# A change to a kernel

A Trainium2 kernel in Tile. Each change is traced through the code before it is run; then its result is given, and at the end why.

## The inputs

The reference program's inputs, by name, type and shape:

~~~text
x: float32 [384, 1024]
src: int32 [6528]
dst: int32 [6528]
edge_type_5: int32 [6528]
L0_gnn_edge_type_weights: float32 [4]
L0_gnn_wq: float32 [1024, 1024]
L0_gnn_bq: float32 [1024]
L0_gnn_wk: float32 [1024, 1024]
L0_gnn_bk: float32 [1024]
L0_gnn_wv: float32 [1024, 1024]
L0_gnn_bv: float32 [1024]
L0_gnn_wiq: float32 [1024, 1024]
L0_gnn_biq: float32 [1024]
L0_gnn_wik: float32 [1024, 1024]
L0_gnn_bik: float32 [1024]
L0_gnn_wiv: float32 [1024, 1024]
L0_gnn_biv: float32 [1024]
L0_gnn_wo: float32 [1024, 1024]
L0_gnn_bo: float32 [1024]
~~~

## The kernel

This version passes the check below.

~~~python
from contextlib import ExitStack
import concourse.bass as bass
import concourse.tile as tile
from concourse import mybir
from concourse.masks import make_identity
from concourse._compat import with_exitstack
F32 = mybir.dt.float32
F32R = mybir.dt.float32r
I32 = mybir.dt.int32
F16 = mybir.dt.float16
PSC = 32768.0
BF16 = mybir.dt.bfloat16
AF = mybir.ActivationFunctionType
OP = mybir.AluOpType
AX = mybir.AxisListType
N, D, NT, KT, NP = 384, 1024, 3, 8, 8
E = 6528
EC = E // 128
CELLS = N * N
EPS = 1e-5
@with_exitstack
def gnn_kernel(ctx: ExitStack, tc: tile.TileContext, x, edges, erows, etw, wq, wk, wv, wiq, wik, wiv, wo,
               bcol, bo, out):
    nc = tc.nc
    const = ctx.enter_context(tc.tile_pool(name="const", bufs=1))
    big = ctx.enter_context(tc.tile_pool(name="big", bufs=1))
    wpool = ctx.enter_context(tc.tile_pool(name="wpool", bufs=4))
    work = ctx.enter_context(tc.tile_pool(name="work", bufs=2))
    psum = ctx.enter_context(tc.tile_pool(name="psum", bufs=2, space=bass.MemoryType.PSUM))
    dram = ctx.enter_context(tc.tile_pool(name="dram", bufs=1, space=bass.MemoryType.DRAM))
    ctx.enter_context(tc.manual_schedule())
    EB = 6
    NTAB, RNG = 3, EC // 3
    JI = [0, 1, 3, 5, 8, 11, 14, RNG]
    DETECTS = (0, 3, 6, 2, 2, 2, 4, 4, 4, 2, 2, 2, 2, 2, 2, 2)
    ACT, DVE, POOL, SP = nc.scalar, nc.vector, nc.gpsimd, nc.sync
    def bank(tag):
        return psum.tile([128, 512], F32, tag=tag, name=tag, bufs={"g": 3, "a": 1, "s": 4}[tag])
    def home(tag, dtype=F32, n=KT * N):
        return big.tile([128, n], dtype, tag=tag, name=tag)
    chunks = [(n, m) for n in ("v", "q", "k") for m in range(8)]
    chunks += [("iv", j) for j in range(8)]
    for p in range(8):
        chunks += [("iq", p), ("ik", p)]
    chunks += [("o", k) for k in range(8)]
    NCH = len(chunks)
    W = {"v": wv, "q": wq, "k": wk, "iq": wiq, "ik": wik, "iv": wiv, "o": wo}
    units = [[0], [1], [2], [3], [4, 5], [6, 7]] + [[c, c + 1] for c in range(8, 32, 2)]
    unit_of = {c: i for i, u in enumerate(units) for c in u}
    WO = NCH - 8
    raw, whl = {}, {}
    def load(w):
        if w < NCH:
            n, m = chunks[w]
            raw[w] = wpool.tile([128, D], F32, tag="raw", name="raw", bufs=8)
            SP.dma_start(raw[w], W[n][m])
    cols = const.tile([128, 200], F32, name="cols")
    ncol = [0]
    def col(n=1):
        c = ncol[0]
        ncol[0] += n
        return cols[:, c:c + n]
    l1 = const.tile([128, 56], F32, name="l1")
    l1h = l1.bitcast(BF16).rearrange("p (c two) -> p c two", two=2)[:, :, 1]
    t_u, u_u, e_u, pw = col(18), col(18), col(18), col(4)
    u_g = {n: col() for n in ("iq", "ik", "o")}
    t_g = {n: col() for n in ("iq", "ik", "o")}
    def wscale(w):
        n = chunks[w][0]
        if n in u_g:
            return u_g[n]
        return u_u[:, unit_of[w]:unit_of[w] + 1]
    def planes_of(w):
        t = wpool.tile([128, 2, D], F16, tag="whl", name="whl", bufs=8)
        whl[w] = t[:, 0, :], t[:, 1, :]
    def hi(w, eng=None, c=slice(0, D)):
        if w < NCH:
            if w not in whl:
                planes_of(w)
            if eng is None:
                ACT.activation(whl[w][0][:, c], raw[w][:, c], AF.Copy, scale=wscale(w))
            else:
                eng.tensor_scalar(whl[w][0][:, c], raw[w][:, c], wscale(w), None, op0=OP.mult)
    def lo(w, eng=None, c=slice(0, D)):
        if w < NCH:
            (eng or DVE).scalar_tensor_tensor(whl[w][1][:, c], raw[w][:, c], wscale(w), whl[w][0][:, c],
                                              op0=OP.mult, op1=OP.subtract)
    def own_sum(c):
        planes_of(c)
        ACT.activation(whl[c][1].bitcast(BF16), raw[c], AF.Abs, accum_out=l1[:, c:c + 1])
    def pow2(dst, src, floor):
        DVE.tensor_scalar(dst.bitcast(I32), src.bitcast(I32), 0x7F800000, None, op0=OP.bitwise_and)
        DVE.tensor_scalar(dst, dst, floor, 2.0 ** -14, op0=OP.max, op1=OP.mult)
    def bound_mm(i):
        ps = bank("s")
        for j, c in enumerate(units[i]):
            nc.tensor.matmul(ps[:, 0:1], ones.to_broadcast([128, 128]), l1h[:, c:c + 1],
                             start=(j == 0), stop=(j == len(units[i]) - 1))
        return ps
    def bound_scale(i, ps):
        t, u, e = (a[:, i:i + 1] for a in (t_u, u_u, e_u))
        pow2(t, ps[:, 0:1], 1.0e-30)
        DVE.reciprocal(u, t)
        DVE.tensor_scalar(e, t, 2.0 ** -10, None, op0=OP.mult)
    scans = [(n, m) for n in ("iq", "ik", "o") for m in range(8)]
    sbuf = {}
    def scan_load(i):
        if 0 <= i < 24:
            n, m = scans[i]
            sbuf[i] = wpool.tile([128, D], F32, tag="scan", name="scan", bufs=3)
            SP.dma_start(sbuf[i], W[n][m])
    def scan_sum(i):
        if 0 <= i < 24:
            t = sbuf.pop(i)
            ACT.activation(t, t, AF.Abs, accum_out=l1[:, 32 + i:33 + i])
    xall = home("F", n=NT * D)
    xt = [xall[:, t * D:(t + 1) * D] for t in range(NT)]
    xna = home("D", n=NT * D)
    xn = [xna[:, t * D:(t + 1) * D] for t in range(NT)]
    ert = work.tile([128, N], F32, tag="e", name="er", bufs=EB)
    er = ert[:, :2 * EC].bitcast(I32)
    bc = const.tile([128, 48], F32, name="bc")
    ew = const.tile([128, 4], F32, name="ew")
    ed = const.tile([128, 3 * EC], I32, name="ed")
    SP.dma_start(xt[0], x[0:128, :])
    load(0)
    SP.dma_start(xt[1], x[128:256, :])
    SP.dma_start(xt[2], x[256:384, :])
    SP.dma_start(er, erows)
    load(1)
    SP.dma_start(ed, edges)
    SP.dma_start(bc, bcol)
    SP.dma_start(ew, etw.partition_broadcast(128))
    for c in range(2, 7):
        load(c)
    ident = const.tile([128, 128], F32, name="ident")
    make_identity(nc, ident)
    upper = const.tile([128, 128], F32, name="upper")
    epsc, sq, dump, onec = (col() for _ in range(4))
    w8 = col(12)
    ones = onec.bitcast(BF16)[:, 0:1]
    EPSC = 2.0 ** -22
    DVE.memset(epsc, EPS * EPSC)
    ACT.activation(sq, epsc, AF.Sqrt)
    edge = const.tile([128, 4, EC], F32, name="edge")
    key, cnt, val = (edge[:, c, :] for c in range(3))
    idx = edge[:, 3, :].bitcast(I32)
    tmpe = ed.bitcast(F32).rearrange("p (a c) -> p a c", a=3)
    tabs = [dram.tile([CELLS + 128, 1], F32, name=f"tab{g}") for g in range(NTAB)]
    ma = const.tile([128, NT, N], F32, name="ma")
    krow = dram.tile([EC, 128], F32, name="krow")
    zero = work.tile([128, N], F32, tag="e", name="zero", bufs=EB)
    mbt = {}
    def mask_consts():
        POOL.memset(ones, 1.0)
        POOL.memset(upper, 1.0)
        POOL.affine_select(upper, upper, pattern=[[1, 128]], compare_op=OP.is_gt, fill=0.0, base=0,
                           channel_multiplier=-1)
        POOL.iota(dump.bitcast(I32), pattern=[[0, 1]], base=CELLS, channel_multiplier=1)
        POOL.tensor_copy(w8[:, 8:9], dump.bitcast(I32))
        POOL.memset(zero, 0.0)
    def mask_fill():
        POOL.memset(ma, -3.0e38)
        for j in range(NT):
            POOL.tensor_scalar(ma[:, j, j * 128:(j + 1) * 128], ident, 3.0e38, -3.0e38, op0=OP.mult, op1=OP.add)
    def table_clear(g):
        SP.dma_start(tabs[g][:CELLS, :].rearrange("(j p m) o -> p j (m o)", p=128, m=N),
                     zero[:, None, :].to_broadcast([128, NT, N]))
    def mask_keys():
        POOL.tensor_copy(ed.bitcast(F32), ed)
        POOL.tensor_scalar(tmpe[:, 0, :], tmpe[:, 0, :], float(N), None, op0=OP.mult)
        POOL.tensor_tensor(key, tmpe[:, 0, :], tmpe[:, 1, :], OP.add)
    def softplus_a():
        DVE.tensor_scalar(w8[:, 0:4], ew, 0.0, None, op0=OP.max)
        DVE.scalar_tensor_tensor(w8[:, 4:8], ew, -1.0, ew, op0=OP.mult, op1=OP.min)
    def softplus_b():
        ACT.activation(w8[:, 4:8], w8[:, 4:8], AF.Exp)
        ACT.activation(w8[:, 4:8], w8[:, 4:8], AF.Ln, bias=1.0)
        ACT.activation(sq, epsc, AF.Exp)
    def softplus_c():
        DVE.tensor_tensor(w8[:, 4:8], w8[:, 4:8], w8[:, 0:4], OP.add)
        DVE.tensor_scalar(w8[:, 4:8], w8[:, 4:8], 8.0, 1.0e-37, op0=OP.mult, op1=OP.max)
    def mask_values():
        t, ty = tmpe[:, 0, :], tmpe[:, 2, :]
        POOL.tensor_scalar(val, ty, 0.0, w8[:, 7:8], op0=OP.is_equal, op1=OP.mult)
        for i in range(4):
            POOL.tensor_scalar(t, ty, float(i + 1), w8[:, 4 + i:5 + i], op0=OP.is_equal, op1=OP.mult)
            POOL.tensor_tensor(val, val, t, OP.add)
    krt = work.tile([128, N], F32, tag="e", name="kr", bufs=EB)
    kf = ert[:, :2 * EC]
    def key_rows():
        POOL.tensor_copy(kf, er)
        POOL.tensor_scalar(kf[:, :EC], kf[:, :EC], float(N), None, op0=OP.mult)
        POOL.tensor_tensor(krt[:, :EC], kf[:, :EC], kf[:, EC:], OP.add)
        SP.dma_start(krow.rearrange("c j -> (c j)").rearrange("(p e) -> p e", p=128), krt[:, :EC])
    rows = {}
    PA = 6
    sc_order = [r * RNG + j for j in range(RNG) for r in range(NTAB)]
    def parts(g):
        return [(r * RNG + g * PA, min(r * RNG + (g + 1) * PA, (r + 1) * RNG)) for r in range(NTAB)]
    krv = {}
    def key_load(g, s):
        if s == 0:
            krv[g] = work.tile([128, 2 * NT * N], F32, tag="pt", name="rows")
        c0, c1 = parts(g)[s]
        dst = krv[g][:, s * PA * 128:(s * PA + c1 - c0) * 128]
        for c in range(c0, c1):
            rows[c] = krv[g][:, (s * PA + c - c0) * 128:(s * PA + c - c0 + 1) * 128]
        SP.dma_start(dst, krow[c0:c1, :].rearrange("c j -> (c j)").partition_broadcast(128))
    def mask_base():
        for j in range(NT):
            d = work.tile([128, N], F32, tag="e", name="d", bufs=EB)
            POOL.tensor_tensor(d[:, :128], ident, w8[:, 7:8].to_broadcast([128, 128]), OP.mult)
            blk = ma[:, j, j * 128:(j + 1) * 128]
            POOL.tensor_tensor(blk, blk, d[:, :128], OP.add)
    def mask_detect(c):
        jk = work.tile([128, 128], BF16, tag="junk", name="junk", bufs=2)
        DVE.scalar_tensor_tensor(jk, rows[c], key[:, c:c + 1], upper,
                                 op0=OP.is_equal, op1=OP.mult, accum_out=cnt[:, c:c + 1])
    def mask_index(j0, j1):
        k, n, i, t0 = (a.rearrange("p (r j) -> p r j", r=NTAB)[:, :, j0:j1] for a in (key, cnt, idx, tmpe[:, 0, :]))
        DVE.scalar_tensor_tensor(t0, n, 2.0 * CELLS, k, op0=OP.mult, op1=OP.add)
        DVE.tensor_scalar(i, t0, w8[:, 8:9], None, op0=OP.min)
    nde, nsc = [0], [0]
    def detects(n):
        for i in range(nde[0], min(EC, nde[0] + n)):
            mask_detect(sc_order[i])
            if i + 1 == NTAB * JI[1]:
                mask_index(JI.pop(0), JI[0])
            nde[0] = i + 1
    def scatters(n):
        for i in range(nsc[0], min(EC, nsc[0] + n)):
            c = sc_order[i]
            POOL.indirect_dma_start(out=tabs[c // RNG],
                                    out_offset=bass.IndirectOffsetOnAxis(ap=idx[:, c:c + 1], axis=0),
                                    in_=val[:, c:c + 1], in_offset=None)
            nsc[0] = i + 1
    def mask_load(g):
        assert nsc[0] == EC
        if g % 2 == 0:
            mbt["t"] = work.tile([128, 2, NT, N], F32, tag="pt", name="mbs")
        mbt[g] = mbt["t"][:, g % 2, :, :]
        POOL.dma_start(mbt[g], tabs[g][:CELLS, :].rearrange("(j p m) o -> p j (m o)", p=128, m=N))
    def mask_select(g):
        DVE.copy_predicated(ma, mbt[g].bitcast(I32), mbt[g])
    hT = home("A", F16, 2 * KT * N).rearrange("p (a k n) -> p a k n", a=2, k=KT)
    lnt = work.tile([128, N], F32, tag="e", name="lnt", bufs=EB)
    lps = {}
    def lcol(t, i, n=1):
        return lnt[:, 24 * t + i:24 * t + i + n]
    def ln_stats(t):
        st = lnt[:, 80 + 12 * t:92 + 12 * t]
        for h in range(2):
            DVE.bn_stats(st[:, 6 * h:6 * h + 6], xt[t][:, h * 512:(h + 1) * 512])
        DVE.bn_aggr(lcol(t, 0, 2), st.rearrange("p (a b) -> p a b", a=2))
    def ln_root(t):
        ACT.activation(lcol(t, 2), lcol(t, 1), AF.Sqrt, bias=epsc, scale=EPSC)
        ACT.activation(lcol(t, 3), lcol(t, 1), AF.Identity, bias=epsc, scale=EPSC)
    def ln_rstd(t):
        root, vq, inv, rstd = (lcol(t, i) for i in (2, 3, 4, 5))
        DVE.reciprocal(inv, root)
        DVE.scalar_tensor_tensor(root, vq, inv, root, op0=OP.mult, op1=OP.add)
        DVE.reciprocal(rstd, root)
        DVE.tensor_scalar(lcol(t, 6), lcol(t, 0), rstd, -1.0, op0=OP.mult, op1=OP.mult)
    def ln_norm(t, c0, c1, eng):
        src, dst = xt[t][:, c0:c1], xn[t][:, c0:c1]
        if eng is ACT:
            ACT.activation(dst, src, AF.Identity, bias=lcol(t, 6), scale=lcol(t, 5))
        else:
            eng.tensor_scalar(dst, src, lcol(t, 0), lcol(t, 5), op0=OP.subtract, op1=OP.mult)
    def ln_turn(t, half):
        ps = lps[t, half] = bank("s" if t < 2 else "ga"[half])
        for j in range(4):
            k = half * 4 + j
            nc.tensor.transpose(ps[:, j * 128:(j + 1) * 128], xn[t][:, k * 128:(k + 1) * 128], ident)
    def hblk(t, half, s):
        return hT[:, s, half * 4:half * 4 + 4, t * 128:(t + 1) * 128]
    def ln_hi(t, half, eng=ACT):
        ps = lps[t, half].rearrange("p (k n) -> p k n", k=4)
        if eng is ACT:
            ACT.activation(hblk(t, half, 0), ps, AF.Relu)
        else:
            eng.tensor_scalar(hblk(t, half, 0), ps, 0.0, None, op0=OP.max)
    def ln_lo(t, half):
        DVE.scalar_tensor_tensor(hblk(t, half, 1), lps[t, half].rearrange("p (k n) -> p k n", k=4), 0.0,
                                 hblk(t, half, 0), op0=OP.max, op1=OP.subtract)
    def warm(n):
        for i in range(n):
            ps = bank("g")
            nc.tensor.transpose(ps[:, :128], ident, ident)
    mask_consts()
    warm(20)
    ln_stats(0)
    ln_root(0)
    ln_rstd(0)
    ln_norm(0, 0, 512, DVE)
    ln_norm(0, 512, D, POOL)
    own_sum(0)
    ln_turn(0, 0)
    ln_turn(0, 1)
    ln_stats(1)
    ln_root(1)
    b0 = bound_mm(0)
    ln_rstd(1)
    ln_norm(1, 0, 512, ACT)
    ln_norm(1, 512, D, POOL)
    ln_hi(0, 0)
    bound_scale(0, b0)
    ln_hi(0, 1)
    ln_stats(2)
    ln_root(2)
    ln_turn(1, 0)
    ln_turn(1, 1)
    hi(0, DVE, slice(0, 512))
    hi(0, DVE, slice(512, D))
    ln_rstd(2)
    ln_norm(2, 0, 512, DVE)
    ln_norm(2, 512, D, ACT)
    ln_hi(1, 0)
    ln_hi(1, 1)
    own_sum(1)
    key_rows()
    for s in range(NTAB):
        key_load(0, s)
    ln_turn(2, 0)
    ln_turn(2, 1)
    lo(0, c=slice(0, 512))
    lo(0, c=slice(512, D))
    ln_hi(2, 0, DVE)
    ln_hi(2, 1)
    ln_lo(0, 0)
    ln_lo(1, 0)
    ln_lo(0, 1)
    ln_lo(1, 1)
    ln_lo(2, 0)
    ln_lo(2, 1)
    b1 = bound_mm(1)
    bound_scale(1, b1)
    hi(1)
    lo(1)
    softplus_a()
    softplus_b()
    mask_keys()
    def mm3(ps, lhi, llo, rhi, rlo, first, last):
        nc.tensor.matmul(ps, lhi, rhi, start=first, stop=False)
        nc.tensor.matmul(ps, lhi, rlo, start=False, stop=False)
        nc.tensor.matmul(ps, llo, rhi, start=False, stop=last)
    def colmm(ps, w, src, k):
        h, l = whl[w]
        mm3(ps[:, :N], h[:, k * 128:(k + 1) * 128], l[:, k * 128:(k + 1) * 128],
            src[:, 0, k, :], src[:, 1, k, :], k == 0, k == KT - 1)
    vkF = home("B").rearrange("p (k n) -> p k n", k=KT)
    vT = home("C", F16, 2 * KT * N).rearrange("p (a k n) -> p a k n", a=2, k=KT)
    qT = home("E", F16, 2 * KT * N).rearrange("p (a k n) -> p a k n", a=2, k=KT)
    fl = {"v": vkF, "k": vkF}
    pl = {"v": vT, "q": qT}
    BI = {"q": 0, "k": 1, "v": 2, "iq": 3, "ik": 4, "iv": 5}
    amax = {n: col(8) for n in "vqk"}
    top = {n: col() for n in "vqk"}
    t_x, u_x, B_x, a_x = ({n: col() for n in "vqk"} for _ in range(4))
    bsum = col(3)
    smx8 = col(8)
    ba = {"q": col(8), "k": col(8)}
    t_A, u_A, t_out, nscale, cc, smx = (col() for _ in range(6))
    sA, bA = col(8), col(8)
    def bias(n):
        return bc[:, BI[n] * 8:BI[n] * 8 + 8]
    def evict(n, m, w, ps):
        ACT.activation(fl[n][:, m, :], ps[:, :N], AF.Identity, bias=bias(n)[:, m:m + 1],
                       scale=e_u[:, unit_of[w]:unit_of[w] + 1])
    def absmax(n, m):
        (DVE if (n, m) in AMX else POOL).tensor_reduce(amax[n][:, m:m + 1], fl[n][:, m, :], axis=AX.X, op=OP.max, apply_absolute_value=True)
    AMX = {(n, m) for n in "vqk" for m in range(8)}
    def x_top(n):
        DVE.tensor_reduce(top[n], amax[n], axis=AX.X, op=OP.max)
    def x_turn(n):
        ps = bank("s")
        nc.tensor.transpose(ps[:, :128], top[n].to_broadcast([128, 128]), ident)
        return ps
    def x_scale(n, ps):
        DVE.tensor_reduce(top[n], ps[:, :128], axis=AX.X, op=OP.max)
        pow2(t_x[n], top[n], 1.0e-3)
        DVE.reciprocal(u_x[n], t_x[n])
    def x_hi(n, k):
        DVE.tensor_scalar(pl[n][:, 0, k, :], fl[n][:, k, :], u_x[n], None, op0=OP.mult)
    def x_lo(n, k):
        DVE.scalar_tensor_tensor(pl[n][:, 1, k, :], fl[n][:, k, :], u_x[n], pl[n][:, 0, k, :],
                                 op0=OP.mult, op1=OP.subtract)
    def bias_sums():
        for i, n in enumerate(("iq", "ik", "iv")):
            ACT.activation(smx8, bias(n), AF.Abs, accum_out=bsum[:, i:i + 1])
    def bias_mm():
        ps = bank("s")
        nc.tensor.matmul(ps[:, 0:3], ones.to_broadcast([128, 128]),
                         bsum.bitcast(BF16).rearrange("p (c two) -> p c two", two=2)[:, :, 1], start=True, stop=True)
        DVE.tensor_copy(bsum, ps[:, 0:3])
    def g_mm(n):
        i = 32 + 8 * ("iq", "ik", "o").index(n)
        ps = bank("s")
        nc.tensor.matmul(ps[:, 0:8], ones.to_broadcast([128, 128]), l1h[:, i:i + 8], start=True, stop=True)
        return ps
    def g_scale(n, ps):
        DVE.tensor_reduce(smx, ps[:, 0:8], axis=AX.X, op=OP.max)
        if n != "o":
            i = "qk".index(n[1])
            DVE.tensor_scalar(B_x[n[1]], u_x[n[1]], 2.0 ** -15, None, op0=OP.mult)
            DVE.scalar_tensor_tensor(smx, bsum[:, i:i + 1], B_x[n[1]], smx, op0=OP.mult, op1=OP.add)
        pow2(t_g[n], smx, 1.0e-30 if n == "o" else 1.0e-3)
        DVE.reciprocal(u_g[n], t_g[n])
        if n != "o":
            DVE.scalar_tensor_tensor(a_x[n[1]], u_x[n[1]], 2.0 ** -15, u_g[n], op0=OP.mult, op1=OP.mult)
            DVE.tensor_scalar(ba[n[1]], bias(n), a_x[n[1]], None, op0=OP.mult)
    def common_scale():
        DVE.tensor_tensor(cc, a_x["q"], a_x["k"], OP.mult)
        DVE.reciprocal(nscale, cc)
        DVE.tensor_scalar(nscale, nscale, -0.125, None, op0=OP.mult)
    def mask_scale(j):
        DVE.tensor_scalar(ma[:, j, :], ma[:, j, :], cc, -3.0e38, op0=OP.mult, op1=OP.max)
    U0 = unit_of[24]
    bob = {}
    def ao_scale():
        DVE.tensor_reduce(smx, t_u[:, U0:U0 + 4], axis=AX.X, op=OP.max)
        DVE.tensor_scalar(smx, smx, t_x["v"], 2.0 ** 30, op0=OP.mult, op1=OP.mult)
        DVE.tensor_tensor(smx, smx, bsum[:, 2:3], OP.add)
        pow2(t_A, smx, 1.0e-30)
        DVE.reciprocal(u_A, t_A)
        DVE.tensor_scalar(pw[:, 0:1], u_A, t_x["v"], None, op0=OP.mult)
        for i in range(2):
            DVE.tensor_scalar(sA[:, i:8:2], t_u[:, U0:U0 + 4], pw[:, 0:1], None, op0=OP.mult)
        DVE.tensor_scalar(bA, bias("iv"), u_A, None, op0=OP.mult)
    def out_scale():
        DVE.tensor_tensor(t_out, t_A, t_g["o"], OP.mult)
    own_at = {0: [2], 1: [3, 4], 2: [5, 6], 3: [7, 8], 4: [9]}
    hi_at = {1: [2], 2: [3], 3: [4, 5], 4: [6], 5: [7]}
    bnd_at = {(0, 6): 2, (1, 3): 3, (2, 3): 4, (3, 3): 5, (5, 1): 6}
    for c in range(10, 32):
        own_at[c - 5] = [c]
    for c in range(8, 34):
        hi_at[c - 2] = [c]
    for i in range(7, len(units)):
        bnd_at[units[i][0] - 3, 1] = i
    SCAN0 = 8
    pend, post = [], []
    def flush(q):
        while q:
            q.pop(0)()
    def slot_head(w):
        flush(pend)
        for c in hi_at.get(w, []):
            hi(c)
        for c in own_at.get(w, []):
            own_sum(c)
        scan_sum(w - SCAN0)
        for c in hi_at.get(w, []):
            lo(c)
        flush(post)
        load(w + 7)
        scan_load(w - SCAN0 + 3)
    def slot_mid(w, k):
        if (w, k) in bnd_at:
            bound_scale(bnd_at[w, k], bound_mm(bnd_at[w, k]))
    X_AT = {9: "v", 17: "q", 25: "k"}
    PL_AT = {}
    for i in range(8):
        PL_AT.setdefault(10 + i, []).append(("v", i))
    for n, s in (("q", 18), ("k", 26)):
        for i in range(8):
            PL_AT.setdefault(s + (i if i < 4 else 4 + (i - 4) // 2), []).append((n, i))
    def slot_extra(w):
        if w in X_AT:
            x_top(X_AT[w])
        for n, k in PL_AT.get(w, []):
            x_hi(n, k)
            x_lo(n, k)
        if w == 0:
            softplus_c()
            mask_values()
        if w < NTAB:
            table_clear(w)
        if 3 <= w < 6:
            key_load(1, w - 3)
        if 9 <= w < 12:
            key_load(2, w - 9)
        if w == 13:
            mask_fill()
        if w == 16:
            mask_base()
        if w == 6:
            bias_sums()
        if w < 24:
            detects(DETECTS[w] if w < 16 else 2)
        if w >= 3:
            scatters(2)
        if w >= 29:
            mask_load(w - 29)
        if w == 29:
            bob["b"] = wpool.tile([128, D], F32, tag="scan", name="scan", bufs=3)
            SP.dma_start(bob["b"], bo.partition_broadcast(128))
        if w >= 31:
            for t in range(NT):
                POOL.tensor_tensor(xt[t], xt[t], bob["b"], OP.add)
    def slot_pe(w, k):
        slot_mid(w, k)
        if w == 7 and k == 3:
            bias_mm()
        if k == 5 and w in X_AT:
            ps = x_turn(X_AT[w])
            post.append(lambda: x_scale(X_AT[w], ps))
        if k == 5 and w == 18:
            ps = g_mm("iq")
            post.append(lambda: g_scale("iq", ps))
        if k == 5 and w == 26:
            ps = g_mm("ik")
            post.append(lambda: g_scale("ik", ps))
            post.append(common_scale)
        if k == 5 and w == 28:
            post.append(ao_scale)
    w = 0
    for n in ("v", "q", "k"):
        if n == "q":
            fl["q"] = home("D").rearrange("p (k n) -> p k n", k=KT)
        for m in range(8):
            slot_head(w)
            slot_extra(w)
            ps = bank("g")
            if w == 0:
                al = (0, N)
                for a, b, ks, (n0, n1) in ((0, 0, range(KT), (0, 256)), (0, 0, range(KT), (256, N)),
                                           (1, 0, range(4), al), (0, 1, range(4), al), (1, 0, range(4, KT), al),
                                           (0, 1, range(4, KT), al)):
                    for k in ks:
                        nc.tensor.matmul(ps[:, n0:n1], whl[0][a][:, k * 128:(k + 1) * 128], hT[:, b, k, n0:n1],
                                         start=(a == b == k == n0 == 0), stop=(b == 1 and k == KT - 1))
                slot_pe(w, 6)
            else:
                for k in range(KT):
                    colmm(ps, w, hT, k)
                    slot_pe(w, k)
            pend.append(lambda n=n, m=m, w=w, ps=ps: (evict(n, m, w, ps), absmax(n, m)))
            w += 1
    pl["k"] = home("A", F16, 2 * KT * N).rearrange("p (a k n) -> p a k n", a=2, k=KT)
    vhl = home("D", F16, NT * 2 * NP * 2 * 64).rearrange("p (t h s d) -> p t h s d", t=NT, h=2 * NP, s=2)
    def v2_evict(u, t, ps):
        a = ps[:, :256].rearrange("p (a b) -> p a b", a=4)
        h, l = (vhl[:, t, 4 * u:4 * u + 4, s, :] for s in range(2))
        ACT.activation(h, a, AF.Copy, scale=2.0 ** -15)
        DVE.scalar_tensor_tensor(l, a, 2.0 ** -15, h, op0=OP.mult, op1=OP.subtract)
    for u in range(4):
        for t in range(NT):
            ps = bank("g")
            for k in range(KT):
                if (t, k) in ((0, 0), (1, 4)):
                    slot_head(w + t)
                    slot_extra(w + t)
                h, l = (a[:, k % 4 * 256:k % 4 * 256 + 256] for a in whl[w + k // 4])
                mm3(ps[:, :256], vT[:, 0, k, t * 128:(t + 1) * 128], vT[:, 1, k, t * 128:(t + 1) * 128], h, l,
                    k == 0, k == KT - 1)
                if t != 1:
                    slot_pe(w + t // 2, k)
            pend.append(lambda u=u, t=t, ps=ps: v2_evict(u, t, ps))
            if t == 1:
                flush(pend)
        w += 2
    kT = pl["k"]
    aoT = home("B", F16, 2 * KT * N).rearrange("p (a k n) -> p a k n", a=2, k=KT)
    qk2 = {}
    gps = {}
    tasks, early = [], pend
    now = [-1]
    W0 = w
    def qk_evict(w):
        n, p = chunks[w]
        g = n[1]
        f = work.tile([128, N], F32, tag="f", name="f", bufs=2)
        ACT.activation(f, gps.pop(w)[:, :N], AF.Identity, bias=ba[g][:, p:p + 1], scale=2.0 ** -15)
        t = qk2[g, p] = work.tile([128, 2, N], F16, tag=g + "2", name=g + "2", bufs=3)
        DVE.tensor_copy(t[:, 0, :], f)
        DVE.tensor_tensor(t[:, 1, :], f, t[:, 0, :], OP.subtract)
    LOPOOL = ()
    def qk_head(w):
        hi(w + 2)
        lo(w + 2, POOL if w + 2 in LOPOOL else None)
        load(w + 7)
    def fill_qk():
        nonlocal w
        for p in range(8):
            for n in ("iq", "ik"):
                tasks.append(lambda w=w: qk_head(w))
                if now[0] < 0:
                    flush(early)
                    flush(tasks)
                gps[w] = bank("g")
                for k in range(KT):
                    colmm(gps[w], w, qT if n == "iq" else kT, k)
                    if now[0] < 0:
                        more(w, k)
                    yield 3
                early.append(lambda w=w: qk_evict(w))
                w += 1
    def more(w, k):
        if k == 1 and w - W0 < 3:
            mask_select(w - W0)
        if k == 4 and w - W0 == 2:
            for j in range(NT):
                mask_scale(j)
        if k == 5 and w == W0 + 2:
            ps = g_mm("o")
            early.append(lambda: g_scale("o", ps))
            early.append(out_scale)
    OT = [(0, 0), (0, 1), (1, 0), (1, 1), (2, 0), (2, 1)]
    oacc = {}
    def omm(a, k, c=(0, 512)):
        t, h = OT[a]
        hh, ll = (z[:, h * 512 + c[0]:h * 512 + c[1]] for z in whl[WO + k])
        mm3(oacc[a][:, c[0]:c[1]], aoT[:, 0, k, t * 128:(t + 1) * 128], aoT[:, 1, k, t * 128:(t + 1) * 128],
            hh, ll, k == 0, k == KT - 1)
    def o_step(k):
        return 3 * k + 9
    def wo_head(k):
        hi(WO + k)
        lo(WO + k)
        load(WO + k + 5)
    def fill_o():
        for k in range(2, 8):
            tasks.append(lambda k=k: wo_head(k))
        for k in range(7):
            for a in range(3):
                while now[0] < o_step(k):
                    yield 0
                if k == 0:
                    oacc[a] = bank("g")
                omm(a, k)
                yield 4
    J = 24
    ma_t = [ma[:, t, :] for t in range(NT)]
    sps, es, sts, pls, avs, aof = {}, {}, {}, {}, {}, {}
    ptv = []
    def pt_setup():
        for _ in range(2):
            f = work.tile([128, 2 * NT * N], F32, tag="pt", name="pt").bitcast(F16)
            ptv.extend(f[:, j * 6 * N:(j + 1) * 6 * N].rearrange("p (c n) -> p c n", c=6) for j in range(2))
    def do_S(j):
        p, t = divmod(j, 3)
        q, k = qk2["q", p], qk2["k", p]
        sps[j] = [bank("s"), bank("s")]
        for i, (a, b) in enumerate(((0, 0), (0, 1), (1, 0))):
            for o in range(2):
                r = slice(o * 64, o * 64 + 64)
                nc.tensor.matmul(sps[j][o][:, :N], q[r, a, t * 128:(t + 1) * 128], k[r, b, :],
                                 start=(i == 0), stop=(i == 2))
    def do_ttr(j, o):
        if o == 0:
            sts[j] = work.tile([128, 8], F32, tag="st", name="st", bufs=5)
            es[j] = [work.tile([128, N], F32, tag="e", name="e", bufs=EB) for _ in range(2)]
        DVE.tensor_tensor_reduce(es[j][o], sps[j][o][:, :N], ma_t[j % 3], nscale, 3.0e38, OP.add, OP.min,
                                 sts[j][:, o:o + 1])
    def do_exp(j, o):
        s = sts[j]
        ACT.activation(es[j][o], es[j][o], AF.Exp, bias=s[:, o:o + 1], scale=-1.0, accum_out=s[:, 2 + o:3 + o])
    def do_norm(j):
        DVE.reciprocal(sts[j][:, 4:6], sts[j][:, 2:4])
        DVE.tensor_scalar(sts[j][:, 4:6], sts[j][:, 4:6], PSC, None, op0=OP.mult)
    def do_hi(j, o):
        if o == 0:
            pls[j] = [work.tile([128, 2, N], F16, tag="pp", name="pp", bufs=6) for _ in range(2)]
        ACT.activation(pls[j][o][:, 0, :], es[j][o], AF.Copy, scale=sts[j][:, 4 + o:5 + o])
    def do_lo(j, o):
        DVE.scalar_tensor_tensor(pls[j][o][:, 1, :], es[j][o], sts[j][:, 4 + o:5 + o], pls[j][o][:, 0, :],
                                 op0=OP.mult, op1=OP.subtract)
    def do_turn(j, o):
        p, t = divmod(j, 3)
        SP.dma_start_transpose(ptv[(2 * p + o) % 4][:, :, t * 128:(t + 1) * 128],
                               pls[j][o].rearrange("p a n -> p (a n)"))
    TERMS = ((0, 0), (1, 0), (0, 1))
    def do_av(p):
        ps = avs[p] = bank("a")
        for k in range(3):
            for j, (sv, sp) in enumerate(TERMS):
                for o in range(2):
                    h = 2 * p + o
                    nc.tensor.matmul(ps[o * 64:o * 64 + 64, :N], vhl[:, k, h, sv, :], ptv[h % 4][:, 3 * sp + k, :],
                                     start=(k == 0 and j == 0), stop=(k == 2 and j == 2))
    def do_ao(p):
        f = aof[p] = work.tile([128, N], F32, tag="aof", name="aof")
        ACT.activation(f, avs.pop(p)[:, :N], AF.Identity, scale=sA[:, p:p + 1], bias=bA[:, p:p + 1])
        ACT.activation(aoT[:, 0, p, :], f, AF.Copy)
        (DVE if p == 7 else POOL).tensor_tensor(aoT[:, 1, p, :], f, aoT[:, 0, p, :], OP.subtract)
    gens = [fill_qk(), fill_o()]
    credit = [0.0]
    def fill(n):
        credit[0] += n
        while credit[0] > 0 and gens:
            try:
                c = next(gens[0])
            except StopIteration:
                gens.pop(0)
                continue
            if c == 0:
                credit[0] = 0.0
                return
            credit[0] -= c
    PRE, RATE = 84, 16
    fill(PRE)
    pt_setup()
    AVLAG = 5
    for j in range(J + 4):
        now[0] = j
        if j < J:
            do_S(j)
        fill(RATE / 2)
        if 0 <= j - AVLAG and (j - AVLAG) % 3 == 0 and (j - AVLAG) // 3 < 8:
            do_av((j - AVLAG) // 3)
        fill(RATE / 2)
        flush(early)
        if 0 <= j - 1 < J:
            for o in range(2):
                do_hi(j - 1, o)
        if j < J:
            do_ttr(j, 0)
            do_ttr(j, 1)
        if 0 <= j - 1 < J:
            for o in range(2):
                do_lo(j - 1, o)
        if j < J:
            do_exp(j, 0)
            do_exp(j, 1)
            do_norm(j)
        if 0 <= j - AVLAG and (j - AVLAG) % 3 == 0 and (j - AVLAG) // 3 < 8:
            do_ao((j - AVLAG) // 3)
        if 0 <= j - 1 < J:
            for o in range(2):
                do_turn(j - 1, o)
        flush(tasks)
    while gens:
        now[0] = 999
        fill(999)
    def finish(a, c=(0, 512)):
        t, h = OT[a]
        y = xall[:, t * D + h * 512 + c[0]:t * D + h * 512 + c[1]]
        DVE.scalar_tensor_tensor(y, oacc[a][:, c[0]:c[1]], t_out, y, op0=OP.mult, op1=OP.add)
        SP.dma_start(out[t * 128:(t + 1) * 128, h * 512 + c[0]:h * 512 + c[1]], y)
    for a in range(3, 6):
        oacc[a] = bank("s")
        for k in range(7):
            omm(a, k)
    for a in range(6):
        omm(a, 7)
        finish(a)
def kernel(x, src, dst, edge_type_5, L0_gnn_edge_type_weights, L0_gnn_wq, L0_gnn_bq, L0_gnn_wk, L0_gnn_bk,
           L0_gnn_wv, L0_gnn_bv, L0_gnn_wiq, L0_gnn_biq, L0_gnn_wik, L0_gnn_bik, L0_gnn_wiv, L0_gnn_biv,
           L0_gnn_wo, L0_gnn_bo):
    import numpy as np
    import concourse.bacc as bacc
    from concourse.bass_utils import run_bass_kernel_spmd
    def rows(w):
        return np.ascontiguousarray(np.asarray(w).reshape(8, 128, 8, 128).transpose(0, 3, 2, 1)).reshape(8, 128, 1024)
    def cols(w):
        return np.ascontiguousarray(np.asarray(w).T).reshape(8, 128, 1024)
    def units(w):
        t = np.ascontiguousarray(np.asarray(w).T).reshape(2, 4, 128, 4, 256)
        return np.ascontiguousarray(t.transpose(3, 0, 2, 1, 4)).reshape(8, 128, 1024)
    ins = {
        "x": np.asarray(x),
        "edges": np.ascontiguousarray(np.concatenate(
            [np.asarray(a).reshape(EC, 128).T for a in (src, dst, edge_type_5)], axis=1)),
        "erows": np.ascontiguousarray(np.concatenate([np.asarray(a).reshape(128, EC) for a in (src, dst)], axis=1)),
        "etw": np.asarray(L0_gnn_edge_type_weights),
        "wq": rows(L0_gnn_wq), "wk": rows(L0_gnn_wk), "wv": rows(L0_gnn_wv),
        "wiq": rows(L0_gnn_wiq), "wik": rows(L0_gnn_wik),
        "wiv": units(L0_gnn_wiv), "wo": cols(L0_gnn_wo),
        "bcol": np.ascontiguousarray(np.concatenate(
            [np.asarray(b).reshape(8, 128).T for b in (L0_gnn_bq, L0_gnn_bk, L0_gnn_bv, L0_gnn_biq, L0_gnn_bik, L0_gnn_biv)],
            axis=1)),
        "bo": np.asarray(L0_gnn_bo),
    }
    nc = bacc.Bacc("TRN2", target_bir_lowering=False, num_devices=1)
    arrays, args = {}, []
    for name, a in ins.items():
        arrays[f"in_{name}_dram"] = a
        args.append(nc.dram_tensor(f"in_{name}_dram", a.shape, mybir.dt.from_np(a.dtype), kind="ExternalInput").ap())
    args.append(nc.dram_tensor("out_0_dram", (N, D), F32, kind="ExternalOutput").ap())
    with tile.TileContext(nc) as tc:
        gnn_kernel(tc, *args)
    r = run_bass_kernel_spmd(nc, [arrays], core_ids=[0])
    return r.results[0]["out_0_dram"]
~~~

## The check

Each version is built for the chip and then run in the instruction-level simulator with its race detector on. The run must end, and the outputs must be finite and agree with the reference within bounds. A version can fail by a data race, a semaphore race, a deadlock, NaN or inf, wrong values, a read of memory that it has not written, or a refusal by the build. The simulator fills memory that was never written with NaN and refuses most reads of bytes that still belong to an earlier tile. Tile gives a tile its slot at its first write; tiles of one tag take their slots in the order in which the code first writes them, while other ready work may be reordered; a deadlock over slots is found when the kernel is built.

## Change 1, to the kernel above

~~~diff
--- before.py
+++ after.py
@@ -92,7 +92,7 @@
         DVE.tensor_scalar(dst.bitcast(I32), src.bitcast(I32), 0x7F800000, None, op0=OP.bitwise_and)
         DVE.tensor_scalar(dst, dst, floor, 2.0 ** -14, op0=OP.max, op1=OP.mult)
     def bound_mm(i):
-        ps = bank("s")
+        ps = bank("a" if i < 2 else "s")
         for j, c in enumerate(units[i]):
             nc.tensor.matmul(ps[:, 0:1], ones.to_broadcast([128, 128]), l1h[:, c:c + 1],
                              start=(j == 0), stop=(j == len(units[i]) - 1))
@@ -122,15 +122,14 @@
     bc = const.tile([128, 48], F32, name="bc")
     ew = const.tile([128, 4], F32, name="ew")
     ed = const.tile([128, 3 * EC], I32, name="ed")
-    SP.dma_start(xt[0], x[0:128, :])
+    SP.dma_start(ew, etw.partition_broadcast(128))
+    for t in range(NT):
+        SP.dma_start(xt[t], x[t * 128:(t + 1) * 128, :])
     load(0)
-    SP.dma_start(xt[1], x[128:256, :])
-    SP.dma_start(xt[2], x[256:384, :])
     SP.dma_start(er, erows)
     load(1)
     SP.dma_start(ed, edges)
     SP.dma_start(bc, bcol)
-    SP.dma_start(ew, etw.partition_broadcast(128))
     for c in range(2, 7):
         load(c)
     ident = const.tile([128, 128], F32, name="ident")
@@ -141,7 +140,7 @@
     ones = onec.bitcast(BF16)[:, 0:1]
     EPSC = 2.0 ** -22
     DVE.memset(epsc, EPS * EPSC)
-    ACT.activation(sq, epsc, AF.Sqrt)
+    ACT.activation(sq, epsc, AF.Exp)
     edge = const.tile([128, 4, EC], F32, name="edge")
     key, cnt, val = (edge[:, c, :] for c in range(3))
     idx = edge[:, 3, :].bitcast(I32)
@@ -176,7 +175,7 @@
     def softplus_b():
         ACT.activation(w8[:, 4:8], w8[:, 4:8], AF.Exp)
         ACT.activation(w8[:, 4:8], w8[:, 4:8], AF.Ln, bias=1.0)
-        ACT.activation(sq, epsc, AF.Exp)
+        ACT.activation(sq, epsc, AF.Sqrt)
     def softplus_c():
         DVE.tensor_tensor(w8[:, 4:8], w8[:, 4:8], w8[:, 0:4], OP.add)
         DVE.tensor_scalar(w8[:, 4:8], w8[:, 4:8], 8.0, 1.0e-37, op0=OP.mult, op1=OP.max)
@@ -269,7 +268,7 @@
         else:
             eng.tensor_scalar(dst, src, lcol(t, 0), lcol(t, 5), op0=OP.subtract, op1=OP.mult)
     def ln_turn(t, half):
-        ps = lps[t, half] = bank("s" if t < 2 else "ga"[half])
+        ps = lps[t, half] = bank("s" if t < 2 else "g")
         for j in range(4):
             k = half * 4 + j
             nc.tensor.transpose(ps[:, j * 128:(j + 1) * 128], xn[t][:, k * 128:(k + 1) * 128], ident)
@@ -289,57 +288,55 @@
             ps = bank("g")
             nc.tensor.transpose(ps[:, :128], ident, ident)
     mask_consts()
+    softplus_a()
+    softplus_b()
     warm(20)
     ln_stats(0)
     ln_root(0)
+    softplus_c()
     ln_rstd(0)
-    ln_norm(0, 0, 512, DVE)
-    ln_norm(0, 512, D, POOL)
-    own_sum(0)
+    ln_norm(0, 0, 512, ACT)
+    ln_norm(0, 512, D, DVE)
     ln_turn(0, 0)
     ln_turn(0, 1)
     ln_stats(1)
     ln_root(1)
-    b0 = bound_mm(0)
+    ln_hi(0, 0)
+    ln_hi(0, 1)
     ln_rstd(1)
     ln_norm(1, 0, 512, ACT)
-    ln_norm(1, 512, D, POOL)
-    ln_hi(0, 0)
-    bound_scale(0, b0)
-    ln_hi(0, 1)
+    ln_norm(1, 512, D, DVE)
+    warm(6)
+    ln_turn(1, 0)
+    ln_turn(1, 1)
     ln_stats(2)
     ln_root(2)
-    ln_turn(1, 0)
-    ln_turn(1, 1)
-    hi(0, DVE, slice(0, 512))
+    own_sum(0)
+    ln_rstd(2)
+    ln_norm(2, 0, 512, ACT)
+    ln_norm(2, 512, D, DVE)
+    ln_hi(1, 0)
+    b0 = bound_mm(0)
+    bound_scale(0, b0)
+    ln_hi(1, 1)
+    ln_turn(2, 0)
+    ln_turn(2, 1)
+    hi(0, None, slice(0, 512))
     hi(0, DVE, slice(512, D))
-    ln_rstd(2)
-    ln_norm(2, 0, 512, DVE)
-    ln_norm(2, 512, D, ACT)
-    ln_hi(1, 0)
-    ln_hi(1, 1)
+    ln_hi(2, 0)
+    ln_hi(2, 1, DVE)
+    lo(0, c=slice(0, 512))
+    lo(0, c=slice(512, D))
     own_sum(1)
     key_rows()
     for s in range(NTAB):
         key_load(0, s)
-    ln_turn(2, 0)
-    ln_turn(2, 1)
-    lo(0, c=slice(0, 512))
-    lo(0, c=slice(512, D))
-    ln_hi(2, 0, DVE)
-    ln_hi(2, 1)
     ln_lo(0, 0)
     ln_lo(1, 0)
+    ln_lo(2, 0)
     ln_lo(0, 1)
     ln_lo(1, 1)
-    ln_lo(2, 0)
     ln_lo(2, 1)
-    b1 = bound_mm(1)
-    bound_scale(1, b1)
-    hi(1)
-    lo(1)
-    softplus_a()
-    softplus_b()
     mask_keys()
     def mm3(ps, lhi, llo, rhi, rlo, first, last):
         nc.tensor.matmul(ps, lhi, rhi, start=first, stop=False)
@@ -432,7 +429,7 @@
         DVE.tensor_tensor(t_out, t_A, t_g["o"], OP.mult)
     own_at = {0: [2], 1: [3, 4], 2: [5, 6], 3: [7, 8], 4: [9]}
     hi_at = {1: [2], 2: [3], 3: [4, 5], 4: [6], 5: [7]}
-    bnd_at = {(0, 6): 2, (1, 3): 3, (2, 3): 4, (3, 3): 5, (5, 1): 6}
+    bnd_at = {(0, 2): 1, (0, 5): 2, (1, 3): 3, (2, 3): 4, (3, 3): 5, (5, 1): 6}
     for c in range(10, 32):
         own_at[c - 5] = [c]
     for c in range(8, 34):
@@ -473,8 +470,9 @@
             x_hi(n, k)
             x_lo(n, k)
         if w == 0:
-            softplus_c()
             mask_values()
+        if w == 12:
+            ACT.activation(sq, epsc, AF.Exp)
         if w < NTAB:
             table_clear(w)
         if 3 <= w < 6:
@@ -525,13 +523,16 @@
             ps = bank("g")
             if w == 0:
                 al = (0, N)
-                for a, b, ks, (n0, n1) in ((0, 0, range(KT), (0, 256)), (0, 0, range(KT), (256, N)),
+                for i, (a, b, ks, (n0, n1)) in enumerate(((0, 0, range(KT), (0, 256)), (0, 0, range(KT), (256, N)),
                                            (1, 0, range(4), al), (0, 1, range(4), al), (1, 0, range(4, KT), al),
-                                           (0, 1, range(4, KT), al)):
+                                           (0, 1, range(4, KT), al))):
+                    slot_pe(w, i)
+                    if i == 2:
+                        hi(1)
+                        lo(1)
                     for k in ks:
                         nc.tensor.matmul(ps[:, n0:n1], whl[0][a][:, k * 128:(k + 1) * 128], hT[:, b, k, n0:n1],
                                          start=(a == b == k == n0 == 0), stop=(b == 1 and k == KT - 1))
-                slot_pe(w, 6)
             else:
                 for k in range(KT):
                     colmm(ps, w, hT, k)
@@ -708,9 +709,9 @@
         if j < J:
             do_S(j)
         fill(RATE / 2)
+        fill(RATE / 2)
         if 0 <= j - AVLAG and (j - AVLAG) % 3 == 0 and (j - AVLAG) // 3 < 8:
             do_av((j - AVLAG) // 3)
-        fill(RATE / 2)
         flush(early)
         if 0 <= j - 1 < J:
             for o in range(2):
~~~

### Trace

1. The diff in order:
- `bound_mm` takes tag "a" (1 bank) for units 0 and 1, and "s" for the rest.
- The `ew` DMA moves to the front of SP, and the three x loads precede `load(0)`.
- The first dummy on `sq` becomes Exp, and the one in `softplus_b` becomes Sqrt.
- `ln_turn(2, 1)` moves from "a" to "g".
- The prologue is reordered: softplus comes first, norms run on ACT and DVE instead of POOL, `warm(6)` is added, and `bound_mm(1)`, `hi(1)` and `lo(1)` are removed.
- `bnd_at` gains (0, 2): 1, and unit 2 moves to (0, 5).
- `softplus_c` leaves slot 0, and a dummy Exp enters slot 12.
- The w == 0 matmul loop calls `slot_pe(w, i)` before each of its six groups, with `hi(1)` and `lo(1)` at i == 2.
- In the attention loop `do_av` follows both fills.

2. Bank counts. Tags g, a and s hold 3+1+4 = 8 banks, unchanged. The "s" prologue sequence is now turn(0,0), turn(0,1), turn(1,0), turn(1,1): exactly four, none waiting. The fifth is `bound_mm(2)` at (0, 5). It waits for a release by one of the `ln_lo` calls on DVE, all written before slot 0. Those need `ln_hi` and the turns, all earlier on their engines.

3. Tag "a" has one bank: b0, then `bound_mm(1)`, then `do_av(0)`. Could the second wait on a reader issued after it? b0's only reader is `pow2(t, ps[:, 0:1], ...)` in `bound_scale(0, b0)`, on DVE in the prologue. The reader of the second is `bound_scale(1)`, written at once after its matmul by `slot_mid`. `do_av(0)` comes at j = 5. Each acquisition follows its predecessor's reader, so the chain ends.

4. Tag "g": 20 warms, 6 more warms, turn(2,0), turn(2,1), slot 0's `ps`, then slot 1's. A warm bank has only PE writes, so its reuse stays on PE. With three banks, the two turns and slot 0's `ps` fit together. Slot 1 needs one freed: `ln_lo(2, 0)` and `ln_lo(2, 1)` are in the prologue on DVE. Does any DVE instruction ahead of them need PE work from slot 1? DVE has `ln_hi(2, 1, DVE)`, `lo(0)` and the `ln_lo` calls, which need only prologue turns and ACT results. No cycle.

5. Prologue walked per engine.
ACT: Exp dummy, softplus Exp, Ln, Sqrt dummy, root 0, norm 0 low half, hi(0,0), hi(0,1), root 1 at its written place, norm 1, root 2, `own_sum(0)`, norm 2, `ln_hi(1,0)`, `ln_hi(1,1)`, `hi(0)` low half, `ln_hi(2,0)`, `own_sum(1)`.
DVE: softplus_a, stats 0, softplus_c, rstd 0, norm 0 upper, stats 1, rstd 1, norm 1, stats 2, rstd 2, norm 2, `bound_scale(0)`, `hi(0)` upper, `ln_hi(2,1)`, `lo(0)`, `ln_lo` six times.
This list places root 1 wrongly on ACT; step 6 corrects it.

6. Root 1 precedes `ln_hi(0, 0)` in the text, since `ln_root(1)` comes first. It needs `ln_stats(1)` on DVE, which sits behind norm 0's upper half; that half needs `ln_rstd(0)`. PE: warms, turn 0 pair, warms, turn 1 pair, `bound_mm(0)`, turn 2 pair. `bound_mm(0)` needs `own_sum(0)`, earlier than ACT's norm 2, which needs rstd 2, which needs root 2. Every wait points to an earlier written line.

7. Softplus. Who writes `ew` before `softplus_a`? The SP DMA at the front. `w8[:, 4:8]` goes DVE, ACT, ACT, DVE, then is read by POOL in `mask_values` in slot 0. POOL writes only `w8[:, 8:9]`, different columns. Tile derives these waits. The dummies read `epsc`, memset before them; `sq` is read by nothing, so Exp for Sqrt changes no result. The Trainium skill's ScalarE page says the back end places a load before each activation that needs a set; the dummies only pull a load forward.

8. Norm engines. ACT form: Identity with `lcol(t, 6)` and `lcol(t, 5)`, that is x·rstd − mean·rstd, both written by `ln_rstd`. DVE form is subtract then mult. Both read SBUF and write `xn`; halves 0:512 and 512:1024 cover all of D for each t. `ln_hi(2, 1, DVE)` reads PSUM and writes F16 in SBUF, a legal VectorE route; max with 0 equals Relu.

9. `hi(0, None, slice(0, 512))` takes the ACT branch with `whl[0]` made by `own_sum(0)` and `u_u[:, 0]` by `bound_scale(0)`. The two `lo(0)` halves overwrite the Abs dump in plane 1 after it. Tag "whl" first writes stay 0, 1, 2: `own_sum(0)`, `own_sum(1)`, then slot 0's `own_sum(2)`. Raw loads 0 to 7 fill 8 buffers.

10. Slot 0's loop. `slot_head(0)` issues `own_sum(2)` and `load(7)`. At i = 0 and 1 no key matches. At i = 2, `bound_mm(1)` reads l1 column 1 from the prologue; `bound_scale(1)` writes `u_u[:, 1]`; then `hi(1)`, `lo(1)`. At i = 5 unit 2 ([2]) reads column 2. `hi(2)` is at slot 1, after it. Slot 1's `colmm` reads `whl[1]`, written by then.

11. Does the interleaved `start=True` disturb slot 0's open sum? The Trainium skill's PSUM page says a first matmul clears the bits of its own 2 KiB bank only; `ps` is "g", the bound is "a" or "s". The chained `a == b == k == n0 == 0` is true only for the first matmul of group 0; columns 256 to 383 of group 1 find bits clear and overwrite. The `enumerate` keeps groups and flags unchanged.

12. DVE meets `mask_detect` in slot 0 ahead of `bound_scale(1)`. Its `rows` need the krow DMA, from POOL `key_rows`; `key` needs `mask_keys`. Neither needs PE or later DVE work. POOL then does `mask_values`, needing `softplus_c`, done. No cycle.

13. `do_av` after both fills. No flush sits between the old places, so credits and generated work are unchanged; only PE order is. For p = 0 it is at j = 5, reading ptv 0 and 1 filled by turns for j 0 to 2, written in iterations 1 to 3. The buffer is rewritten by p = 2, first in iteration 7; last p = 7 runs at j = 26. `fill_o` uses plane k from j ≥ 3k+9, while `do_ao(k)` is at 3k+5, so the fills do not need the delayed `do_av`.

14. Weighing: no unordered access, cycle or unwritten read appeared. The riskiest new access is `bound_mm(1)` on the single "a" bank inside slot 0's open accumulation; it closes by `bound_scale(0, b0)` in the prologue and the separate bank. The forecast is a pass.

Verdict before the run: it passes the check (chance of passing: 91 in 100).

### Result

The version passed the check.

## Why change 1 passed

A near version deadlocked:

~~~text
DeadlockException: Deadlock detected!
Tile s_244 (needed by I-245, InstMatmult from kernel.py::97) is waiting for a slot of tag 's' (without tag= or offset=, a tile's tag is its name) of pool 'psum' (bufs=4); all of that tag's slots are held by s_185, s_190, s_220, s_225.
Tile raw_352 (needed by I-353, InstDMACopy from kernel.py::56) is waiting for a slot of tag 'raw' (without tag= or offset=, a tile's tag is its name) of pool 'wpool' (bufs=8); all of that tag's slots are held by raw_101, raw_293, raw_86, raw_89, raw_93, raw_95, raw_97, raw_99.
If the tiles on a line above must be live at the same time, raise bufs= for their tag or give some of them another tag.
[cut]
~~~

From that version to this one:

~~~diff
--- before.py
+++ after.py
@@ -93,5 +93,5 @@
         DVE.tensor_scalar(dst, dst, floor, 2.0 ** -14, op0=OP.max, op1=OP.mult)
     def bound_mm(i):
-        ps = bank("s")
+        ps = bank("a" if i < 2 else "s")
         for j, c in enumerate(units[i]):
             nc.tensor.matmul(ps[:, 0:1], ones.to_broadcast([128, 128]), l1h[:, c:c + 1],
@@ -269,5 +269,5 @@
             eng.tensor_scalar(dst, src, lcol(t, 0), lcol(t, 5), op0=OP.subtract, op1=OP.mult)
     def ln_turn(t, half):
-        ps = lps[t, half] = bank("s" if t < 2 else "ga"[half])
+        ps = lps[t, half] = bank("s" if t < 2 else "g")
         for j in range(4):
             k = half * 4 + j
@@ -429,6 +429,6 @@
         DVE.tensor_tensor(t_out, t_A, t_g["o"], OP.mult)
     own_at = {0: [2], 1: [3, 4], 2: [5, 6], 3: [7, 8], 4: [9]}
-    hi_at = {0: [1], 1: [2], 2: [3], 3: [4, 5], 4: [6], 5: [7]}
-    bnd_at = {(0, 2): 1, (0, 6): 2, (1, 3): 3, (2, 3): 4, (3, 3): 5, (5, 1): 6}
+    hi_at = {1: [2], 2: [3], 3: [4, 5], 4: [6], 5: [7]}
+    bnd_at = {(0, 2): 1, (0, 5): 2, (1, 3): 3, (2, 3): 4, (3, 3): 5, (5, 1): 6}
     for c in range(10, 32):
         own_at[c - 5] = [c]
@@ -528,4 +528,7 @@
                                            (0, 1, range(4, KT), al))):
                     slot_pe(w, i)
+                    if i == 2:
+                        hi(1)
+                        lo(1)
                     for k in ks:
                         nc.tensor.matmul(ps[:, n0:n1], whl[0][a][:, k * 128:(k + 1) * 128], hT[:, b, k, n0:n1],
~~~

The weakest place is b0, because the reordered prologue puts `bound_mm(0)` behind all four layer-norm turns of t = 0 and 1. Tag "s" has four banks, and those turns take all four. Each stays held until its last reader, an `ln_lo` call on DVE, and all of those are written after `bound_scale(0, b0)`. The code uses `tc.manual_schedule()`, and the deadlock bears out that DVE keeps written order here: an `ln_lo(0, 0)` taken ahead of `bound_scale(0, b0)` would have freed a slot.

In the near version `bound_mm` used `bank("s")` for every unit, making b0 the fifth "s" tile. It needs an `ln_lo`, which sits behind `bound_scale(0, b0)`, which needs b0: a cycle. The message shows it: s_244 waits for the matmul in `bound_mm`, with s_185, s_190, s_220 and s_225 holding the slots, likely the turns (0,0), (0,1), (1,0) and (1,1). raw_352 waiting is likely a consequence, since `lo(0)` on DVE is stuck behind it.

`ps = bank("a" if i < 2 else "s")` breaks the cycle: b0 takes the bank "a" and its only reader, `pow2` in `bound_scale(0)`, frees it. The rule, slots held until the last access, here a read, comes from the code and the message. In the first kernel b0 was the third "s" tile, written before the turns of t = 1 and freed by `bound_scale(0, b0)`.

The trace in hindsight. The forecast was right. Steps 2 and 3 decided it: exactly four turns on "s", and b0 on "a" with its reader following.

Step 5 lists ACT as "hi(0,0), hi(0,1), root 1"; `ln_root(1)` comes before `ln_hi(0, 0)`, as step 6 corrects. Step 12 says "DVE meets `mask_detect` in slot 0"; `DETECTS[0]` is 0, so slot 0 runs none and the first are in slot 1. Step 4's list of DVE work ahead of the last `ln_lo` calls leaves out `bound_scale(0, b0)`, which needs b0's matmul on PE; that matmul is in the prologue, so the step's conclusion holds. None of these changes the verdict.

Step 14 names `bound_mm(1)` as riskiest, while the near run broke at a `bound_mm` tile that is likely b0. The run settles the doubts about slot cycles in the build; it settles nothing about the chip.

To carry over. When a prologue is reordered under a manual schedule, count the tiles of each PSUM tag in first-write order, and check that a tile beyond `bufs` waits on no reader queued behind that tile's own consumer on the same engine.
